# A change to a kernel

A Trainium2 kernel in raw Bass. Each change is traced through the code before it is run; then its result is given, and at the end why.

## The inputs

From the reference program:

~~~python
kernel_name = 'mk_perceiver_d4_seqx_r4_acc3f0'
~~~

The reference program's inputs, by name, type and shape:

~~~text
x: float32 [1, 128, 256]
ctx_768: float32 [1, 12544, 192]
L0_xattn_Wq: float32 [256, 256]
L0_xattn_bq: float32 [256]
L0_xattn_Wk: float32 [192, 256]
L0_xattn_bk: float32 [256]
L0_xattn_Wv: float32 [192, 256]
L0_xattn_bv: float32 [256]
L0_xattn_Wo: float32 [256, 256]
L0_xattn_bo: float32 [256]
L0_attn_Wq: float32 [256, 256]
L0_attn_Wk: float32 [256, 256]
L0_attn_Wv: float32 [256, 256]
L0_attn_Wproj: float32 [256, 256]
L0_attn_lq1: float32 [16]
L0_attn_lk1: float32 [16]
L0_attn_lq2: float32 [16]
L0_attn_lk2: float32 [16]
L0_ffn_w1: float32 [8, 256, 1024]
L0_ffn_b1: float32 [8, 1024]
L0_ffn_w2: float32 [8, 1024, 256]
L0_ffn_b2: float32 [8, 256]
L1_xattn_W_d2v: float32 [256, 192]
L1_xattn_b_d2v: float32 [256]
L1_xattn_W_img: float32 [256, 256]
L1_xattn_b_img: float32 [256]
L1_xattn_W_txt: float32 [256, 256]
L1_xattn_b_txt: float32 [256]
L1_xattn_W_att0: float32 [128, 256]
L1_xattn_b_att0: float32 [128]
L1_xattn_W_att1: float32 [128, 256]
L1_xattn_b_att1: float32 [128]
L1_xattn_W_f1: float32 [1024, 512]
L1_xattn_b_f1: float32 [1024]
L1_xattn_W_f2: float32 [256, 1024]
L1_xattn_b_f2: float32 [256]
L1_attn_W0: float32 [256, 256]
L1_attn_A_init: float32 [256, 8]
L1_attn_B_init: float32 [8, 256]
L1_attn_log_lr: float32 [256]
L1_attn_Wq: float32 [256, 256]
L1_attn_Wk: float32 [256, 256]
L1_attn_Wv: float32 [256, 256]
L1_attn_Wo: float32 [256, 256]
L1_attn_Wg: float32 [256, 256]
L1_attn_ln_g: float32 [256]
L1_attn_ln_b: float32 [256]
L1_attn_ls_g: float32 [256]
L1_ffn_gamma: float32 [256]
L1_ffn_beta: float32 [256]
L1_ffn_w_q: float32 [2048, 256]
L1_ffn_keys: float32 [8, 64, 2, 128]
L1_ffn_key_in: float32 [4096, 256]
L1_ffn_key_out: float32 [4096, 256]
L2_xattn_w_q: float32 [256, 1024]
L2_xattn_w_k: float32 [192, 1024]
L2_xattn_w_v: float32 [192, 1024]
L2_xattn_w_o: float32 [1024, 256]
L2_xattn_b_o: float32 [256]
L2_attn_W_q: float32 [256, 256]
L2_attn_b_q: float32 [256]
L2_attn_W_k: float32 [256, 256]
L2_attn_b_k: float32 [256]
L2_attn_W_v: float32 [256, 256]
L2_attn_b_v: float32 [256]
L2_attn_W_o: float32 [256, 256]
L2_attn_b_o: float32 [256]
L2_ffn_w_router: float32 [256]
L2_ffn_w_block: float32 [256, 256]
L3_xattn_Wq: float32 [256, 256]
L3_xattn_bq: float32 [256]
L3_xattn_Wkv: float32 [512, 192]
L3_xattn_bkv: float32 [512]
L3_xattn_Wo: float32 [256, 256]
L3_xattn_bo: float32 [256]
L3_attn_w_qkv: float32 [256, 3072]
L3_attn_w_out: float32 [1024, 256]
L3_attn_b_out: float32 [256]
L3_ffn_Wq: float32 [16, 256, 64]
L3_ffn_Wk: float32 [16, 256, 64]
L3_ffn_Wv: float32 [16, 8, 256, 64]
L3_ffn_Wo: float32 [16, 8, 64, 256]
L3_ffn_Wsel_v: float32 [16, 8, 256]
L3_ffn_Wsel_o: float32 [16, 8, 256]
L3_ffn_ln1_g: float32 [256]
L3_ffn_ln1_b: float32 [256]
L3_ffn_ln2_g: float32 [256]
L3_ffn_ln2_b: float32 [256]
L3_ffn_W1: float32 [256, 1024]
L3_ffn_b1: float32 [1024]
L3_ffn_W2: float32 [1024, 256]
L3_ffn_b2: float32 [256]
~~~

## The kernel

This version passes the check below. Parts that the changes do not touch are left out, as marked.

~~~python
import numpy as np
import concourse.bass as bass
from concourse import mybir
from contextlib import ExitStack
F32, BF16, F16 = mybir.dt.float32, mybir.dt.bfloat16, mybir.dt.float16
U32, I32 = mybir.dt.uint32, mybir.dt.int32
ALU = mybir.AluOpType
ACT = mybir.ActivationFunctionType
AX = mybir.AxisListType.X
T, C = 128, 256
NKV, CKV = 12544, 192
TILES = NKV // 128
CHUNK = 448
CHUNKS = NKV // CHUNK
RING = 4
PACK = 3 * 128 + CKV + 2
H = 16
# ... lines 18 to 20 left out
LAMBDA_INIT = 0.8 - 0.6 * float(np.exp(-0.3 * 4))
def columns(sizes):
    at, out = 0, {}
    for name, n in sizes:
        out[name] = (at, n)
# ... lines 26 to 32 stand in the diff
            ("b_d2v", 2), ("b_img", 2), ("b_txt", 256), ("b_att0", 1), ("b_att1", 1), ("r_att0", 128),
            ("r_att1", 128), ("b_f1", 1024), ("b_f2", 256)],
    "l1a": [("w0", 512), ("wq", 512), ("wk", 512), ("wv", 512), ("wo", 512), ("wg", 512), ("a", 16), ("b", 256),
            ("loglr", 256), ("lng", 256), ("lnb", 256), ("lsg", 256)],
    "l1f": [("wq", 4096), ("keys", 1024), ("gamma", 2), ("beta", 2)],
# ... lines 38 to 50 stand in the diff
WA_COLS = max(W_AT[k][1] for k in LAYERS[0::2])
WB_COLS = max(W_AT[k][1] for k in LAYERS[1::2])
TERN = 8704 - 4096
WA_COLS = max(WA_COLS, 8704)
assert W_AT["l1a"][1] <= TERN
BIG = NKV * 2
class Steps:
    def __init__(self, eng, name, sems, known, found):
        self.eng, self.name, self.sems, self.known, self.found = eng, name, sems, known, found
# ... lines 60 to 62 left out
    def sig(self, step=None):
        self.n += 1
        if step is not None:
            assert (self.layer, self.name, step) not in self.found, step
            self.found[(self.layer, self.name, step)] = self.n
        return self.sems[(self.layer, self.name)], 1
    def own(self):
        return self.sems[(self.layer, self.name)], self.n
    def at(self, engine, step, layer=None):
        layer = layer or self.layer
        if self.known is not None:
            assert (layer, engine, step) in self.known, (layer, engine, step)
        return self.sems[(layer, engine)], (self.known or {}).get((layer, engine, step), 1)
    def link(self, ins, step=None):
        ins.then_inc(*self.sig(step))
        self.eng.wait_ge(*self.own())
def bc(ap, axis, n):
    v = ap.unsqueeze(axis)
    shape = list(v.shape)
    shape[axis] = n
    return v.broadcast_to(shape)
def heads(ap, h):
    return ap.rearrange("p (h d) -> p h d", h=h)
def program(nc, d, upto, known, found):
    ctx = ExitStack()
    with ctx:
        def sb(name, shape, dt=F32):
            return ctx.enter_context(nc.sbuf_tensor(name, shape, dt))
        def sem(name):
            return ctx.enter_context(nc.semaphore(name))
        sp = act = dve = pe = pool = None
# ... lines 94 to 96 left out
        big = sb("big", [128, BIG])
        x = sb("x", [128, C])
        xn = sb("xn", [128, C])
        xnT = sb("xnT", [128, 2, 128])
        tmp = sb("tmp", [128, C])
        sm = sb("sm", [128, 96])
        ps = ctx.enter_context(nc.psum_tensor("ps", [128, 8, 512], F32))
        psf = ps[:, :, :].rearrange("p b n -> p (b n)")
        bigb = big[:, :].bitcast(BF16)
        def K(name, rows=128):
            a, n = C_AT[name]
            return consts[0:rows, a:a + n]
        ident = K("ident")
        def W(layer, name):
            a, n = W_AT[layer][0][name]
            return (wa if LAYERS.index(layer) % 2 == 0 else wb)[:, a:a + n]
        def Wk(layer, name, k):
            return W(layer, name).rearrange("p (k n) -> p k n", k=k)
        sems = {(l, e): sem(f"{l}_{e}_steps") for l in layers for e in ("pe", "act", "dve", "pool")}
        loaded = {l: sem(f"{l}_weights_loaded") for l in layers}
        consts_loaded, x_loaded, stored = sem("consts_loaded"), sem("x_loaded"), sem("out_stored")
        block = ctx.enter_context(nc.Block())
        def norm_dve(S, src, dst, groups, width, eps, tag, centre=True, col=0):
# ... lines 120 to 133 left out
        def norm_pool(S, groups, tag, col=0):
# ... lines 135 to 138 left out
        def enter_dve(S):
            norm_dve(S, x[:, :], xn[:, :], 1, C, 1e-5, "xn")
            S.eng.wait_ge(*S.at("pe", "xnT"))
            S.link(nc.vector.tensor_copy(xnT[:, :, :], ps[:, 0, 0:256].rearrange("p (c t) -> p c t", c=2)), "xnT")
        def transposes(dst, src, n, w=128):
# ... lines 144 to 146 left out
        def enter_pe(S):
            S.eng.wait_ge(*S.at("dve", "xn"))
            transposes(ps[:, 0, :], xn[:, :], 2).then_inc(*S.sig("xnT"))
            S.eng.wait_ge(*S.at("dve", "xnT"))
        def mm(out, pairs):
            for i, (a, b) in enumerate(pairs):
                last = nc.tensor.matmul(out, a, b, start=(i == 0), stop=(i == len(pairs) - 1))
            return last
        def leave_dve(S, out_ps, bias, also=None):
# ... lines 156 to 168 left out
        def softmax_act(S, s, tag):
            S.eng.wait_ge(*S.at("dve", tag + "_shifted"))
            nc.scalar.activation(s, s, ACT.Exp).then_inc(*S.sig(tag + "_exp"))
        XA = {"l0x": dict(dh=16, nm=2, scale=0.25, clip=True, n=0),
              "l2x": dict(dh=64, nm=8, scale=0.125, clip=False, n=1),
              "l3x": dict(dh=16, nm=2, scale=0.25, clip=False, n=2)}
        chunk_in = [sem(f"ctx_chunk_loaded{i}") for i in range(2)]
        tile_in = [sem(f"ctx_tile_loaded{i}") for i in range(RING)]
        group_in, group_hi, group_lo, group_stored = (sem("tile_group_loaded"), sem("tile_group_hi"),
                                                      sem("tile_group_lo"), sem("tile_group_stored"))
        split_ctx = nc.dram_tensor("split_ctx", (TILES, 2, 128, PACK), F16, kind="Internal").ap()
        cast_done, max_mm_done, max_red_done = sem("ctx_chunk_cast"), sem("max_scores_ready"), sem("max_scores_reduced")
        score_done, clip_done, probs_done, u_done = (sem("scores_ready"), sem("scores_clipped"),
                                                     sem("probs_ready"), sem("probs_used"))
        def area(at, *shape, dt=F32, rows=128):
            n = int(np.prod(shape))
            v = big[0:rows, at:at + n] if dt == F32 else big[:, :].bitcast(dt)[0:rows, 2 * at:2 * at + n]
            if len(shape) == 2:
                v = v.rearrange("p (a b) -> p a b", a=shape[0])
            return v
# ... lines 189 to 191 left out
        G4 = area(5120, 2048, dt=F16, rows=66)
        G2 = area(6144, 2048, rows=66)
# ... lines 194 to 199 left out
        parts = area(13312, RING, 2 * PACK, dt=F16).rearrange("p r (s n) -> p r s n", s=2)
# ... lines 201 to 203 left out
        hi7, lo7 = hl7[:, 0, :].rearrange("p (t n) -> p t n", t=GROUP), hl7[:, 1, :].rearrange("p (t n) -> p t n", t=GROUP)
        P = area(15626, 2, 1024)
        Ph, Pl = area(17674, 2, 1024, dt=F16), area(18698, 2, 1024, dt=F16)
        Mb = area(20096, 2048)
        diag = area(22144, 2048)
# ... lines 209 to 216 stand in the diff
        newmax = sb("newmax", [128, 16])
        cabs = sb("cabs", [128, 4])
        flag = sb("flag", [128, 4])
        def ctx_chunk(which, m):
            src = d["ctxT1"] if which == 0 else d["ctxT2"]
            return src[:, bass.ds(m * CHUNK, CHUNK)]
        def xattn_sp(l):
            n = XA[l]["n"]
            base = n * (CHUNKS // 2) * 32
# ... lines 226 to 252 left out
            if n == 0:
                sp.wait_ge(group_lo, TILES // GROUP)
                store(TILES // GROUP - 1)
                sp.wait_ge(group_stored, TILES // GROUP * 32)
            for half in range(2):
# ... lines 258 to 264 stand in the diff
                if half:
                    sp.wait_ge(u_done, b)
                else:
                    sp.wait_ge(max_mm_done, (n + 1) * CHUNKS * 4)
# ... lines 269 to 275 left out
        def xattn_act(S, l):
            cfg = XA[l]
# ... lines 278 to 282 left out
            def cast(m, u, first):
# ... lines 284 to 291 left out
                else:
                    nc.scalar.activation(c1b[:, u, :], c1[:, u, :], ACT.Copy)
                    nc.scalar.activation(c2b[:, u, :], c2[:, u, :], ACT.Copy).then_inc(cast_done, 1)
# ... lines 295 to 298 left out
            if n == 0:
                act.wait_ge(group_in, 16)
                nc.scalar.activation(hi7, pk7, ACT.Copy).then_inc(group_hi, 1)
            with act.Fori(1, CHUNKS // 2) as i:
                cast(i * 2, 0, False)
                cast(i * 2 + 1, 1, False)
                if n == 0:
# ... lines 306 to 311 stand in the diff
                    if not first:
                        act.wait_ge(u_done, t - 1 + b)
                    if cfg["clip"]:
                        act.wait_ge(clip_done, t + 1 + b)
                        src = P[:, u, :]
                    else:
                        act.wait_ge(score_done, t + 1 + b)
                        src = psf[:, u * 1024:u * 1024 + 1024]
                    nc.scalar.activation(Ph[:, u, :], src, ACT.Exp).then_inc(ph_done, 1)
                    nc.scalar.activation(P[:, u, :], src, ACT.Exp).then_inc(probs_done, 1)
# ... lines 322 to 326 left out
                S.eng.wait_ge(u_done, b + TILES)
                nc.scalar.activation(U1[:, half * 1024:half * 1024 + 1024], psf[:, 2048:3072], ACT.Copy)
                nc.scalar.activation(U2[:, half * 1024:half * 1024 + 1024], psf[0:65, 3072:4096], ACT.Copy
                                     ).then_inc(*S.sig(f"U{half}"))
        def xattn_pe(S, l):
            cfg = XA[l]
            n, nm, dh = cfg["n"], cfg["nm"], cfg["dh"]
            hpc = 128 // dh
            S.eng.wait_ge(loaded[l], 16)
            wq, wkT, wv, wo = Wk(l, "wq", 2), Wk(l, "wkT", nm), Wk(l, "wv", 2), Wk(l, "wo", nm)
# ... lines 337 to 342 stand in the diff
            for g in range(0, 2048, width):
                m = g // (hpc * 128)
                mm(psf[:, g:g + width], [(wkT[:, m, 0:128], Qbd[:, g:g + width])])
                last = mm(psf[:, 2048 + g:2048 + g + width], [(wkT[:, m, 128:256], Qbd[:, g:g + width])])
# ... lines 347 to 350 left out
            last.then_inc(*S.sig("G2"))
# ... lines 352 to 364 left out
            maxes(0, 0, True)
            maxes(1, 1, False)
            with pe.Fori(1, CHUNKS // 2) as i:
                maxes(i * 2, 0, False)
# ... lines 369 to 375 stand in the diff
            last.then_inc(*S.sig("maxrow"))
            S.eng.wait_ge(*S.at("dve", "maxrow"))
            def uses(r):
                return len(range(r, TILES, RING))
            def scores(t, u, r, turn):
                b = (2 * n + half) * TILES
                pe.wait_ge(tile_in[r], turn * 16 + 16 + (2 * n + half) * uses(r) * 16)
                hi, lo = parts[:, r, 0, :], parts[:, r, 1, :]
# ... lines 384 to 389 left out
                last.then_inc(score_done, 1)
            def gather(t, u, r, stop=False):
                b = (2 * n + half) * TILES
                hi, lo = parts[:, r, 0, :], parts[:, r, 1, :]
                def add(bank, rows, lhsT, rhs, stop=False):
                    return nc.tensor.matmul(ps[0:rows, bank, :], lhsT, rhs, start=False, stop=stop,
                                            skip_group_check=True)
                halves = [(g, slice(g * 512, g * 512 + 512)) for g in range(2)]
                pe.wait_ge(ph_done, t + 1 + b)
                for g, s in halves:
                    add(4 + g, 128, hi[:, 384:512], Ph[:, u, s])
                    add(4 + g, 128, lo[:, 384:512], Ph[:, u, s])
                    add(6 + g, 65, hi[:, 512:577], Ph[:, u, s])
                    add(6 + g, 65, lo[:, 512:577], Ph[:, u, s])
                pe.wait_ge(lo_done, t + 1 + b)
                for g, s in halves:
# ... lines 406 to 412 stand in the diff
                    pe.wait_ge(probs_done, b)
                for g in range(4):
                    nc.tensor.matmul(ps[:, 4 + g, :], zeros[:, 0:128], zeros[:, :], start=True, stop=False,
                                     skip_group_check=True)
                scores(0, 0, 0, 0)
                scores(1, 1, 1, 0)
                with pe.Fori(0, TILES // RING) as i:
                    for k in range(RING):
                        gather(i * RING + k, k % 2, k)
                        scores(i * RING + (k + 2), k % 2, (k + 2) % RING, i + (k + 2) // RING)
                gather(TILES - 2, 0, (TILES - 2) % RING)
                gather(TILES - 1, 1, (TILES - 1) % RING, True)
# ... lines 425 to 431 stand in the diff
            if cfg["clip"]:
                S.eng.wait_ge(*S.at("dve", "CK"))
                for h in range(H):
                    a = 512 + h * wvh
# ... lines 436 to 443 left out
        def rest(eng, t, u, b):
            eng.wait_ge(probs_done, t + 1 + b)
            eng.tensor_tensor(Pl[:, u, :], P[:, u, :], Ph[:, u, :], ALU.subtract).then_inc(lo_done, 1)
        def xattn_dve(S, l):
            cfg = XA[l]
# ... lines 449 to 454 stand in the diff
                    S.link(nc.vector.tensor_scalar(qT[:, m * 128:m * 128 + 128], src, W(l, "bq")[:, m:m + 1], scale,
                                                   ALU.add, ALU.mult))
                else:
                    S.link(nc.vector.tensor_scalar(qT[:, m * 128:m * 128 + 128], src, scale, None, ALU.mult))
# ... lines 459 to 467 left out
            S.eng.wait_ge(*S.at("pe", "G2"))
# ... lines 469 to 499 left out
            if cfg["clip"]:
                S.link(nc.vector.tensor_scalar(runmax[:, :], runmax[:, :], -1.0e4, 1.0e4, ALU.max, ALU.min))
            if n == 0:
                dve.wait_ge(group_stored, TILES // GROUP * 32)
# ... lines 504 to 539 stand in the diff
                S.link(nc.vector.tensor_scalar(CK2, K("ones", 65), flag[0:65, 1:2], None, ALU.mult), "CK")
            S.eng.wait_ge(*S.at("pe", "o"))
            wvh = dh + 1
            per = 512 // wvh
            for h0 in range(0, H, per):
# ... lines 545 to 565 left out
        ph_done, lo_done = sem("probs_hi_ready"), sem("probs_lo_ready")
        run_done, clip1_done, abs_steps = sem("running_max_updated"), sem("scores_bounded"), sem("absmax_steps")
        zeros = sb("zeros", [128, 512])
# ... lines 569 to 584 left out
        def project_pe(S, src, n, w, name="out"):
# ... lines 586 to 661 left out
        expert_in = [sem(f"expert_loaded{i}") for i in range(2)]
        up_done, biased_done, gelu_done, down_done, y_done = (sem("expert_up"), sem("expert_biased"),
                                                              sem("expert_gelu"), sem("expert_down"), sem("expert_y"))
# ... lines 665 to 698 left out
        def l0f_dve(S):
            S.eng.wait_ge(loaded["l0f"], 16)
            def expert(e, u):
# ... lines 702 to 706 left out
                nc.vector.tensor_tensor(yT[:, :, bass.ds(e * TE, TE)], heads(ps[:, 2 + u, 0:2 * TE], 2),
                                        bc(W("l0f", "b2")[:, bass.ds(e * 2, 2)], 2, TE), ALU.add).then_inc(y_done, 1)
# ... lines 709 to 721 left out
        at = 0
# ... lines 723 to 754 left out
        bit_in = [sem(f"l1x_chunk_loaded{i}") for i in range(2)]
        bs = {(p, e): sem(f"l1x_{p}_{e}") for p in ("pv0", "pv1") for e in ("pe", "act", "dve")}
# ... lines 757 to 759 left out
        stage_sem = {x: sem("l1x_" + x) for x in ("ctx_rounded", "ctx_cast", "vis_product", "vis_out", "max_taken",
                                                   "vis_rounded", "features_cast", "img_product", "img_out",
                                                   "kv_product", "kv_out", "score_product", "score_out", "score_max")}
        max_found = sem("l1x_max_found")
        def stage(x, p, m):
            return stage_sem[x], m + (1 + STAGE_BASE.get((p, x), 0))
        def slots(engine, *order):
            most = max(lag for _, lag in order)
            def slot(s, odd):
                for fn, lag in order:
                    if not isinstance(s, int) or 0 <= s + lag < CHUNKS:
                        fn(s + lag, (odd + lag) % 2)
# ... lines 772 to 789 left out
        def quantise(S, dst, src, j, step=None):
# ... lines 791 to 795 left out
        def per_chunk(engine, fn, start=1, n=CHUNKS):
# ... lines 797 to 813 left out
        def l1x_act(S):
# ... lines 815 to 856 left out
            for a in range(2):
# ... lines 858 to 860 left out
                def kv_out(m, u):
                    act.wait_ge(*stage("kv_product", kp, m))
                    if later(m):
                        act.wait_ge(*stage("score_product", kp, m - 2))
                    nc.scalar.activation(kvT[:, u, :], ps[:, u, 0:CHUNK], ACT.Identity, bias=bias,
                                         scale=osc[:, 3 + a:4 + a]).then_inc(stage_sem["kv_out"], 1)
# ... lines 867 to 884 left out
        def l1x_pe(S):
# ... lines 886 to 918 left out
            for a in range(2):
# ... lines 920 to 925 left out
                def kv_product(m, u):
                    if later(m):
                        pe.wait_ge(*stage("kv_out", kp, m - 2))
                    mm(ps[:, u, 0:CHUNK], [(w[:, c, :], qs[:, c, bass.ds(m * CHUNK, CHUNK)]) for c in range(2)]
                       ).then_inc(stage_sem["kv_product"], 1)
# ... lines 931 to 937 left out
                nc.tensor.matmul(ps[:, 4, :], zeros[:, 0:128], zeros[:, :], start=True, stop=False,
                                 skip_group_check=True)
# ... lines 940 to 1177 left out
        rows = area(5520, 4, 256)
        dots = area(6544, 64)
        prod = area(6608, 1024)
        acc = area(7632, 256)
# ... lines 1182 to 1282 left out
        def l1f_pool(S):
# ... lines 1284 to 1286 left out
            for ph, table in enumerate(("l1f_key_in", "l1f_key_out")):
                b = ph * HK
                with pool.Fori(0, HK // 4) as i:
                    for u in range(4):
                        pool.wait_ge(gidx, i * 4 + (u + 1 + b))
                        pool.wait_ge(filled, 2)
                        nc.gpsimd.indirect_dma_start(
                            rows[:, u, :], None, d[table][:, :],
                            bass.IndirectOffsetOnAxis(ap=idxc[:, u:u + 1], axis=0)).then_inc(grow_[u], 16)
# ... lines 1296 to 1298 left out
        def l2a_pe(S):
            l = "l2a"
            wq, wk, wv, wo = (Wk(l, k, 2) for k in ("wq", "wk", "wv", "wo"))
# ... lines 1302 to 1306 left out
            mm(ps[:, 3, 0:256], [(xnT[:, c, :], wv[:, c, :]) for c in range(2)]).then_inc(*S.sig("qkv"))
# ... lines 1308 to 1327 left out
            S.link(nc.vector.tensor_tensor(Vt, ps[:, 3, 0:256], W(l, "bv"), ALU.add))
# ... lines 1329 to 1348 left out
        def l2f_pe(S):
            S.eng.wait_ge(loaded["l2f"], 16)
            mm(ps[:, 1, 0:256], [(xnT[:, c, :], Wk("l2f", "w", 2)[:, c, :]) for c in range(2)]).then_inc(*S.sig("w"))
            S.eng.wait_ge(*S.at("dve", "sd"))
            mm(ps[:, 2, 0:128], [(K("ones"), sd)]).then_inc(*S.sig("row"))
# ... lines 1354 to 1356 left out
        def l2f_dve(S):
# ... lines 1358 to 1361 left out
            S.eng.wait_ge(*S.at("pe", "row"))
# ... lines 1363 to 1366 left out
            S.link(nc.vector.tensor_tensor(cmp1, cmp1, K("gt"), ALU.mult))
# ... lines 1368 to 1411 left out
            S.link(nc.vector.tensor_tensor(heads(cx, 8), heads(psf[:, 1024:2048], 8), bc(K("bd64"), 1, 8), ALU.mult), "cx")
# ... lines 1413 to 1435 left out
        head_in = [sem(f"head_weights_loaded{i}") for i in range(2)]
        hv_done, hv_mul, hv_sum, ho_mul, ho_T, ho_copy, ho_done = (
            sem("head_values"), sem("head_values_gated"), sem("head_values_summed"), sem("head_out_gated"),
            sem("head_out_transposed"), sem("head_out_copied"), sem("head_out_added"))
# ... lines 1440 to 1466 left out
        def l3f_pe(S):
            l = "l3f"
            wq, wk, sel, w1, w2 = Wk(l, "wq", 2), Wk(l, "wk", 2), Wk(l, "sel", 2), Wk(l, "w1", 2), Wk(l, "w2", 8)
# ... lines 1470 to 1473 left out
            mm(ps[:, 1, 0:256], [(xnT[:, c, :], sel[:, c, :]) for c in range(2)]).then_inc(*S.sig("qk"))
# ... lines 1475 to 1500 left out
            nc.tensor.matmul(ps[:, 4, 0:256], zeros[:, 0:128], zeros[:, 0:256], start=True, stop=False,
                             skip_group_check=True)
            def out(h, u, stop=False):
# ... lines 1504 to 1507 left out
                for k in range(4):
                    last = nc.tensor.matmul(ps[:, 4, 0:256], gvT[:, u, k * 128:k * 128 + 128],
                                            wst[:, u, k * 256:k * 256 + 256], start=False, stop=stop and k == 3,
                                            skip_group_check=True)
# ... lines 1512 to 1526 left out
        def l3f_dve(S):
# ... lines 1528 to 1536 left out
            e4 = geq.rearrange("p (h e j) -> p h e j", h=32, e=8)
# ... lines 1538 to 1581 left out
            def out(h, u, first):
                if not first:
                    dve.wait_ge(ho_T, h - 1)
                nc.vector.tensor_tensor(heads(gv[:, u, :], 8), bc(o4[:, bass.ds(h * 64, 64)], 1, 8),
                                        bc(gs[:, bass.ds(128 + h * 8, 8)], 2, 64), ALU.mult).then_inc(ho_mul, 1)
# ... lines 1587 to 1612 left out
        def l3f_act(S):
            S.eng.wait_ge(*S.at("pe", "qk"))
            nc.scalar.activation(gs, ps[:, 1, 0:256], ACT.Exp, scale=-1.0).then_inc(*S.sig("sel"))
# ... lines 1616 to 1624 left out
        DVE = dict(l0x=lambda S: xattn_dve(S, "l0x"), l2x=lambda S: xattn_dve(S, "l2x"),
                   l3x=lambda S: xattn_dve(S, "l3x"), l0a=l0a_dve, l0f=l0f_dve, l1x=l1x_dve, l1a=l1a_dve,
                   l1f=l1f_dve, l2a=l2a_dve, l2f=l2f_dve, l3a=l3a_dve, l3f=l3f_dve)
        SCAL = dict(l0x=lambda S: xattn_act(S, "l0x"), l2x=lambda S: xattn_act(S, "l2x"),
                    l3x=lambda S: xattn_act(S, "l3x"), l0a=l0a_act, l0f=l0f_act, l1x=l1x_act, l1a=l1a_act,
                    l1f=l1f_act, l2a=l2a_act, l2f=l2f_act, l3a=l3a_act, l3f=l3f_act)
        POOL = dict(l0x=lambda S: xattn_pool(S, "l0x"), l2x=lambda S: xattn_pool(S, "l2x"), l3x=lambda S: xattn_pool(S, "l3x"), l0a=l0a_pool, l1x=l1x_pool, l1a=l1a_pool, l1f=l1f_pool, l3f=l3f_pool)
        def xattn_pool(S, l):
            if XA[l]["n"] == 0:
# ... lines 1634 to 1644 stand in the diff
            nc.gpsimd.partition_all_reduce(flag[:, 3:4], flag[:, 2:3], 128, bass.bass_isa.ReduceOp.max
                                           ).then_inc(*S.sig("nan"))
        filled = sem("constants_filled")
        SPS = Steps(None, "sp", sems, known, found)
        DVE_S = SPS
# ... lines 1650 to 1657 left out
        def _(eng):
# ... lines 1659 to 1683 left out
        def _(eng):
# ... lines 1685 to 1687 left out
            nc.vector.memset(zeros[:, :], 0.0).then_inc(filled, 1)
# ... lines 1689 to 1696 left out
        def _(eng):
# ... lines 1698 to 1707 left out
        def _(eng):
# ... lines 1709 to 1716 left out
        def _(eng):
# ... lines 1718 to 1725 left out
def chunks(w):
    w = np.asarray(w)
    k = -(-w.shape[0] // 128)
    p = np.zeros((k * 128, w.shape[1]), w.dtype)
    p[:w.shape[0]] = w
    return p.reshape(k, 128, -1).transpose(1, 0, 2).reshape(128, -1)
def column(b):
    return np.asarray(b).reshape(-1, 128).T
def row(b):
    b = np.asarray(b).reshape(1, -1)
    return np.broadcast_to(b, (128, b.shape[1]))
def constants():
# ... lines 1738 to 1743 left out
    selm = np.zeros((128, 66), np.float32)
    selm[:, 64:] = -1
    parts = dict(
        ident=np.eye(128), ones=np.ones((128, 128)), selm=selm, causal=(i[None, :] <= i[:, None]),
# ... lines 1748 to 1753 stand in the diff
        keep=(i == 65)[:, None], less=np.where(i == 65, -1.0, 1.0)[:, None],
        tri8=np.broadcast_to((e8[None, :] < e8[:, None]).reshape(1, 64), (128, 64)))
    return np.concatenate([np.asarray(parts[n], np.float32) for n, _ in CONST_PARTS], axis=1)
def value_weights(wv, bv, dh):
    wv, bv = np.asarray(wv), np.asarray(bv)
    o = np.zeros((CKV + 1, H, dh + 1), wv.dtype)
    o[:CKV, :, :dh] = wv.reshape(CKV, H, dh)
# ... lines 1761 to 1773 stand in the diff
                    lk=row(np.concatenate([g("L0_attn_lk1"), g("L0_attn_lk2")])))
    if layer == "l0f":
        return dict(b1=column(g("L0_ffn_b1")), b2=column(g("L0_ffn_b2")))
    if layer == "l1x":
# ... lines 1778 to 1782 left out
    if layer == "l1a":
        p = "L1_attn_"
        return dict(w0=chunks(g(p + "W0")), wq=chunks(g(p + "Wq").T), wk=chunks(g(p + "Wk").T),
                    wv=chunks(g(p + "Wv").T), wo=chunks(g(p + "Wo").T), wg=chunks(g(p + "Wg").T),
# ... lines 1787 to 1790 left out
        return dict(wq=chunks(g("L1_ffn_w_q").T), keys=keys.transpose(1, 0, 2).reshape(128, -1),
                    gamma=column(g("L1_ffn_gamma")), beta=column(g("L1_ffn_beta")))
    if layer == "l2x":
        p = "L2_xattn_"
        none = np.zeros((1024,), np.float32)
        return dict(wq=chunks(g(p + "w_q")), wkT=cross(g(p + "w_k").T, none),
                    wv=chunks(value_weights(g(p + "w_v"), none, 64)), wo=chunks(g(p + "w_o")), bo=row(g(p + "b_o")))
    if layer == "l2a":
        p = "L2_attn_"
        return dict(wq=chunks(g(p + "W_q")), wk=chunks(g(p + "W_k")), wv=chunks(g(p + "W_v")), wo=chunks(g(p + "W_o")),
                    bq=column(g(p + "b_q")), bk=column(g(p + "b_k")), bv=row(g(p + "b_v")), bo=row(g(p + "b_o")))
    if layer == "l2f":
        return dict(wr=row(g("L2_ffn_w_router")), w=chunks(g("L2_ffn_w_block")))
    if layer == "l3x":
        p = "L3_xattn_"
        wkv = g(p + "Wkv").reshape(16, 2, 16, CKV)
        bkv = g(p + "bkv").reshape(16, 2, 16)
# ... lines 1808 to 1814 stand in the diff
    flat = lambda w: w.transpose(1, 0, 2).reshape(256, -1)
    sel = np.concatenate([g(p + "Wsel_v").reshape(128, 256), g(p + "Wsel_o").reshape(128, 256)]).T
    return dict(wq=chunks(flat(g(p + "Wq"))), wk=chunks(flat(g(p + "Wk"))), sel=chunks(sel), w1=chunks(g(p + "W1")),
                w2=chunks(g(p + "W2")), b1=column(g(p + "b1")), b2=row(g(p + "b2")), g1=row(g(p + "ln1_g")),
                n1=row(g(p + "ln1_b")), g2=row(g(p + "ln2_g")), n2=row(g(p + "ln2_b")))
def arrays_of(a, upto):
# ... lines 1821 to 1824 left out
    rest = ctxT[128:192].reshape(64, TILES, 128).transpose(1, 0, 2)
# ... lines 1826 to 1834 left out
    for l in LAYERS[:upto]:
        parts = weights(a, l)
# ... lines 1837 to 1851 left out
    for _ in range(2):
# ... lines 1853 to 1858 left out
~~~

## The check

Each version is built for the chip and then run in the instruction-level simulator with its race detector on. The run must end, and the outputs must be finite and agree with the reference within bounds. A version can fail by a data race, a semaphore race, a deadlock, NaN or inf, wrong values, a read of memory that it has not written, or a refusal by the build. The simulator fills memory that was never written with NaN and refuses most reads of bytes that still belong to an earlier tile. The race detector takes semaphore waits and drains, with what follows from them, as order. Queue order serves between TensorE's matmuls and transposes, except in the row-tile case below; on another engine it does not order a compute instruction's write after an earlier compute instruction's read, whatever the distance. It also counts as data races, when nothing orders them, two engines on one PSUM bank and 32-partition quadrant, reads included; two matmuls from different row tiles of one tiling mode into one bank and quadrant; and two Pool instructions in which different Q7 cores both read or both write the same 16 partitions, the cores being counted from each operand's start partition. A wait on an engine's compute instruction covers its earlier compute instructions. Most reads of SBUF or PSUM bytes last written under another tensor's name are refused, padding included.

## Change 1, to the kernel above

~~~diff
--- before.py
+++ after.py
@@ -26,7 +26,8 @@
         at += n
     return out, at
 W_PARTS = {
-    "l0x": [("wq", 512), ("wkT", 2 * 322), ("wv", 2 * 16 * 17), ("wo", 512), ("bq", 2), ("bo", 256)],
+    "l0x": [("wq", 512), ("wkT", 2 * 322), ("wv", 2 * 16 * 17), ("wo", 512), ("bq", 2), ("bo", 256),
+            ("wkv", 3 * 768), ("wq2", 1024), ("bq2", 4)],
     "l0a": [("wq", 512), ("wk", 512), ("wv", 512), ("wo", 512), ("lq", 32), ("lk", 32)],
     "l0f": [("b1", 64), ("b2", 16)],
     "l1x": [("d2v", 512), ("img", 512), ("txt", 512), ("att0", 256), ("att1", 256), ("f1", 4096), ("f2", 2048),
@@ -38,13 +39,14 @@
     "l2x": [("wq", 2048), ("wkT", 8 * 322), ("wv", 2 * 16 * 65), ("wo", 2048), ("bo", 256)],
     "l2a": [("wq", 512), ("wk", 512), ("wv", 512), ("wo", 512), ("bq", 2), ("bk", 2), ("bv", 256), ("bo", 256)],
     "l2f": [("wr", 256), ("w", 512)],
-    "l3x": [("wq", 512), ("wkT", 2 * 322), ("wv", 2 * 16 * 17), ("wo", 512), ("bq", 2), ("bo", 256)],
+    "l3x": [("wq", 512), ("wkT", 2 * 322), ("wv", 2 * 16 * 17), ("wo", 512), ("bq", 2), ("bo", 256),
+            ("wkv", 3 * 768), ("wq2", 1024), ("bq2", 4)],
     "l3a": [("wqkv", 6144), ("wo", 2048), ("bo", 256)],
     "l3f": [("wq", 2048), ("wk", 2048), ("sel", 512), ("w1", 2048), ("w2", 2048), ("b1", 8), ("b2", 256),
             ("g1", 256), ("n1", 256), ("g2", 256), ("n2", 256)],
 }
 CONST_PARTS = [("ident", 128), ("ones", 128), ("selm", 66), ("causal", 128), ("neg30", 128), ("neg10", 128),
-               ("lt", 128), ("gt", 128), ("bd64", 128), ("hm16", 8), ("hm64", 2), ("cos8", 8), ("sin8", 8),
+               ("lt", 128), ("gt", 128), ("bd64", 128), ("hm16", 8), ("hm64", 2), ("hm32", 4), ("lorow", 1), ("pick", 64), ("cos8", 8), ("sin8", 8),
                ("cos16", 16), ("sin16", 16), ("pos", 1), ("iota8", 8), ("tri8", 64), ("keep", 1), ("less", 1)]
 W_AT = {k: columns(v) for k, v in W_PARTS.items()}
 C_AT, C_COLS = columns(CONST_PARTS)
@@ -209,8 +211,37 @@
         att_o = area(22144, 1024)
         att_oT = area(23168, 1024)
         mean_o = area(24192, 256)
-        CK = area(16000, 128)
-        CK2 = area(16128, 128, rows=65)
+        CK = area(0, 128)
+        CK2 = area(128, 128, rows=65)
+        QA, QB = area(9216, 2048, dt=F16), area(10240, 2048, dt=F16)
+        Q32 = area(6144, 2048)
+        q32 = area(12800, 512)
+        w1h, w1l, w3_, w4_ = (area(11264 + 384 * i, 768, dt=F16) for i in range(4))
+        P4 = area(2048, RING, 1024)
+        KT4 = area(8192, RING, 256, dt=F16)
+        VV4 = area(8704, RING, 256, dt=F16)
+        khi = area(19722, 2, 256, dt=F16)
+        Lacc = area(22144, 2048)
+        U16 = area(15626, 2048)
+        kv_product_done, kv_cast_done, kv_ready = sem("tile_kv_product"), sem("tile_kv_cast"), sem("tile_kv_ready")
+        shifted_done, lsum_done = sem("scores_shifted"), sem("probs_summed")
+        def tile_slots(engine, *order):
+            most = max(lag for _, lag in order)
+            def slot(s, k):
+                for fn, lag in order:
+                    if not isinstance(s, int) or 0 <= s + lag < TILES:
+                        fn(s + lag, (k + lag) % RING)
+            for s in range(-most, RING):
+                slot(s, s % RING)
+            turns = (TILES - most) // RING
+            with engine.Fori(1, turns) as i:
+                for k in range(RING):
+                    slot(i * RING + k, k)
+            for s in range(turns * RING, TILES):
+                slot(s, s % RING)
+        def after(engine, semaphore, t, back, base):
+            if not isinstance(t, int) or t >= back:
+                engine.wait_ge(semaphore, t + (base + 1 - back))
         qT = att_oT
         sumc = sb("sumc", [128, 2 * CHUNKS])
         runmax = sb("runmax", [128, 16])
@@ -258,7 +289,10 @@
                 b = (2 * n + half) * TILES
                 def tile(t, u, first):
                     if not first:
-                        sp.wait_ge(u_done, t - RING + 1 + b)
+                        if XA[l]["dh"] == 16:
+                            sp.wait_ge(kv_product_done, t - RING + 1 + (n + half) * TILES)
+                        else:
+                            sp.wait_ge(u_done, t - RING + 1 + b)
                     sp.dma_start(parts[:, u, :, :],
                                  split_ctx[bass.ds(t, 1), :, :, :].rearrange("o s p n -> p (o s) n")
                                  ).then_inc(tile_in[u], 16)
@@ -306,6 +340,29 @@
                     act.wait_ge(group_in, i * 16 + 16)
                     act.wait_ge(group_stored, i * 32)
                     nc.scalar.activation(hi7, pk7, ACT.Copy).then_inc(group_hi, 1)
+            if cfg["dh"] == 16:
+                for half in range(2):
+                    b, b16 = (2 * n + half) * TILES, (n + half) * TILES
+                    def probs16(t, r):
+                        u = r % 2
+                        act.wait_ge(shifted_done, t + (1 + b16))
+                        after(act, u_done, t, 2, b)
+                        nc.scalar.activation(Ph[:, u, :], P4[:, r, :], ACT.Exp).then_inc(ph_done, 1)
+                        act.wait_ge(ph_done, t + (1 + b))
+                        nc.scalar.activation(P4[:, r, :], P4[:, r, :], ACT.Exp).then_inc(probs_done, 1)
+                    def kv_cast(t, r):
+                        u = r % 2
+                        act.wait_ge(kv_product_done, t + (1 + b16))
+                        after(act, kv_ready, t, 2, b16)
+                        after(act, u_done, t, RING, b)
+                        nc.scalar.activation(khi[:, u, :], ps[:, 6 + u, 0:256], ACT.Copy)
+                        nc.scalar.activation(heads(VV4[:, r, :], 2)[:, :, 0:64], heads(ps[:, 6 + u, 256:384], 2), ACT.Copy
+                                             ).then_inc(kv_cast_done, 1)
+                    tile_slots(act, (probs16, 1), (kv_cast, 4))
+                    S.eng.wait_ge(u_done, b + TILES)
+                    nc.scalar.activation(U16[:, half * 1024:half * 1024 + 1024], psf[:, 2048:3072], ACT.Copy
+                                         ).then_inc(*S.sig(f"U{half}"))
+                return
             for half in range(2):
                 b = (2 * n + half) * TILES
                 def probs(t, u, first):
@@ -337,6 +394,11 @@
             for m in range(nm):
                 last = mm(psf[:, 512 + m * 128:512 + m * 128 + 128],
                           [(wq[:, c, m * 128:m * 128 + 128], xnT[:, c, :]) for c in range(2)])
+            if dh == 16:
+                wq2 = Wk(l, "wq2", 2)
+                for m in range(4):
+                    last = mm(psf[:, 1024 + m * 128:1152 + m * 128],
+                              [(wq2[:, c, m * 128:m * 128 + 128], xnT[:, c, :]) for c in range(2)])
             last.then_inc(*S.sig("q"))
             S.eng.wait_ge(*S.at("dve", "Qbd"))
             width = min(hpc * 128, 512)
@@ -369,7 +431,7 @@
                 maxes(i * 2 + 1, 1, False)
             S.eng.wait_ge(*S.at("dve", "diag"))
             for g in range(4):
-                if cfg["clip"]:
+                if dh == 16:
                     last = mm(psf[:, g * 512:g * 512 + 512], [(K("ones"), diag[:, g * 512:g * 512 + 512])])
                 else:
                     last = mm(psf[0:66, g * 512:g * 512 + 512], [(K("selm"), diag[:, g * 512:g * 512 + 512])])
@@ -406,7 +468,45 @@
                     add(4 + g, 128, hi[:, 384:512], Pl[:, u, s], stop)
                     last = add(6 + g, 65, hi[:, 512:577], Pl[:, u, s], stop)
                 last.then_inc(u_done, 1)
-            for half in range(2):
+            for half in range(2) if dh == 16 else ():
+                b, b16 = (2 * n + half) * TILES, (n + half) * TILES
+                def kv_product(t, r):
+                    turn16 = (t - r) * (16 // RING) if not isinstance(t, int) else t // RING * 16
+                    pe.wait_ge(tile_in[r], turn16 + (16 + (2 * n + half) * uses(r) * 16))
+                    after(pe, kv_ready, t, 2, b16)
+                    hi, lo = parts[:, r, 0, :], parts[:, r, 1, :]
+                    for m in range(2):
+                        c = slice((2 * half + m) * 128, (2 * half + m) * 128 + 128)
+                        mm(ps[:, 6 + r % 2, m * 128:m * 128 + 128],
+                           [(w1h[:, c], hi[:, 0:128]), (w1l[:, c], hi[:, 0:128]), (w1h[:, c], lo[:, 0:128]),
+                            (w3_[:, c], hi[:, 128:256]), (w4_[0:66, c], lo[0:66, 256:384])])
+                    c = slice(512 + half * 128, 640 + half * 128)
+                    mm(ps[:, 6 + r % 2, 256:384],
+                       [(hi[:, 0:128], w1h[:, c]), (hi[:, 0:128], w1l[:, c]), (lo[:, 0:128], w1h[:, c]),
+                        (hi[:, 128:256], w3_[:, c]), (lo[0:66, 256:384], w4_[0:66, c])]).then_inc(kv_product_done, 1)
+                def scores16(t, r):
+                    pe.wait_ge(kv_ready, t + (1 + b16))
+                    after(pe, shifted_done, t, 2, b16)
+                    for m in range(2):
+                        kt = KT4[:, r, m * 128:m * 128 + 128]
+                        c = slice((2 * half + m) * 512, (2 * half + m) * 512 + 512)
+                        last = mm(ps[:, 2 * (r % 2) + m, :], [(kt, QA[:, c]), (kt, QB[:, c])])
+                    last.then_inc(score_done, 1)
+                def gather16(t, r):
+                    for rhs, ready in ((Ph, ph_done), (Pl, lo_done)):
+                        pe.wait_ge(ready, t + (1 + b))
+                        for m in range(2):
+                            last = nc.tensor.matmul(ps[:, 4 + m, :], VV4[:, r, m * 128:m * 128 + 128],
+                                                    rhs[:, r % 2, m * 512:m * 512 + 512], start=False, stop=False,
+                                                    skip_group_check=True)
+                    last.then_inc(u_done, 1)
+                if half:
+                    S.eng.wait_ge(*S.at("act", "U0"))
+                for g in range(2):
+                    nc.tensor.matmul(ps[:, 4 + g, :], zeros[:, 0:128], zeros[:, :], start=True, stop=False,
+                                     skip_group_check=True)
+                tile_slots(pe, (kv_product, 4), (gather16, 0), (scores16, 3))
+            for half in range(2) if dh != 16 else ():
                 b = (2 * n + half) * TILES
                 if half:
                     S.eng.wait_ge(*S.at("act", "U0"))
@@ -425,7 +525,13 @@
             S.eng.wait_ge(*S.at("act", "U1"))
             wvh = dh + 1
             per = 512 // wvh
-            for h in range(H):
+            if dh == 16:
+                pe.wait_ge(lsum_done, (n + 2) * TILES)
+                for h in range(H):
+                    c = slice(h * 128, h * 128 + 128)
+                    mm(psf[:, h * wvh:h * wvh + 16], [(U16[:, c], K("pick")[:, h % 4 * 16:h % 4 * 16 + 16])])
+                    last = mm(psf[:, h * wvh + 16:h * wvh + 17], [(Lacc[:, c], K("ones")[:, 0:1])])
+            for h in range(H) if dh != 16 else ():
                 a = (h // per) * 512 + (h % per) * wvh
                 last = mm(psf[:, a:a + wvh], [(U1[:, h * 128:h * 128 + 128], wv[:, 0, h * wvh:h * wvh + wvh]),
                                               (U2[:, h * 128:h * 128 + 128], wv[0:65, 1, h * wvh:h * wvh + wvh])])
@@ -449,6 +555,24 @@
             n, nm, dh, scale = cfg["n"], cfg["nm"], cfg["dh"], cfg["scale"]
             hpc = 128 // dh
             S.eng.wait_ge(*S.at("pe", "q"))
+            if dh == 16:
+                for m in range(4):
+                    S.link(nc.vector.tensor_scalar(q32[:, m * 128:m * 128 + 128], psf[:, 1024 + m * 128:1152 + m * 128],
+                                                   W(l, "bq2")[:, m:m + 1], scale, ALU.add, ALU.mult))
+                    S.link(nc.vector.tensor_tensor(heads(Q32[:, m * 512:m * 512 + 512], 4),
+                                                   bc(q32[:, m * 128:m * 128 + 128], 1, 4), bc(K("hm32"), 2, 128),
+                                                   ALU.mult))
+                S.link(nc.vector.tensor_copy(QA, Q32))
+                S.link(nc.vector.tensor_tensor(QB, Q32, QA, ALU.subtract))
+                wkv = Wk(l, "wkv", 3)
+                S.link(nc.vector.tensor_copy(w1h, wkv[:, 0, :]))
+                S.link(nc.vector.tensor_tensor(w1l, wkv[:, 0, :], w1h, ALU.subtract))
+                S.link(nc.vector.tensor_copy(w3_, wkv[:, 1, :]))
+                S.link(nc.vector.tensor_tensor(w3_[64:128, :], wkv[64:128, 1, :], w3_[64:128, :], ALU.subtract))
+                S.link(nc.vector.tensor_copy(w4_[0:66, :], wkv[0:66, 2, :]))
+                S.link(nc.vector.tensor_scalar(Q32[0:66, 0:768], wkv[0:66, 2, :], K("keep", 66), None, ALU.mult))
+                S.link(nc.vector.scalar_tensor_tensor(w4_[0:66, :], w4_[0:66, :], K("less", 66), Q32[0:66, 0:768],
+                                                      ALU.mult, ALU.add))
             for m in range(nm):
                 src = psf[:, 512 + m * 128:512 + m * 128 + 128]
                 if "bq" in W_AT[l][0]:
@@ -504,36 +628,41 @@
             S.link(nc.vector.tensor_tensor(heads(diag, H), bc(ident, 1, H), bc(runmax[:, :], 2, 128), ALU.mult),
                    "diag")
             S.eng.wait_ge(*S.at("pe", "maxrow"))
-            if cfg["clip"]:
+            if dh == 16:
                 S.link(nc.vector.tensor_copy(Mb, psf[:, 0:2048]))
+                S.link(nc.vector.memset(Lacc, 0.0), "maxrow")
+                for half in range(2):
+                    b, b16 = (2 * n + half) * TILES, (n + half) * TILES
+                    def kv_parts(t, r):
+                        u = r % 2
+                        dve.wait_ge(kv_cast_done, t + (1 + b16))
+                        nc.vector.scalar_tensor_tensor(KT4[:, r, :], khi[:, u, :], K("lorow"), ps[:, 6 + u, 0:256],
+                                                       ALU.mult, ALU.add)
+                        v = heads(VV4[:, r, :], 2)
+                        nc.vector.tensor_tensor(v[:, :, 64:128], heads(ps[:, 6 + u, 256:384], 2), v[:, :, 0:64],
+                                                ALU.subtract).then_inc(kv_ready, 1)
+                    def shift(t, r):
+                        dve.wait_ge(score_done, t + (1 + b))
+                        after(dve, lsum_done, t, RING, b16)
+                        src = psf[:, r % 2 * 1024:r % 2 * 1024 + 1024]
+                        if cfg["clip"]:
+                            nc.vector.tensor_scalar(P4[:, r, :], src, -1.0e4, 1.0e4, ALU.max, ALU.min
+                                                    ).then_inc(clip1_done, 1)
+                            dve.wait_ge(clip1_done, t + (1 + b))
+                            src = P4[:, r, :]
+                        nc.vector.tensor_tensor(P4[:, r, :], src, Mb[:, half * 1024:half * 1024 + 1024], ALU.subtract
+                                                ).then_inc(shifted_done, 1)
+                    tile_slots(dve, (kv_parts, 3), (shift, 2))
             else:
                 S.link(nc.vector.tensor_tensor(G2[64:66, :], G2[64:66, :], psf[64:66, 0:2048], ALU.add))
-            S.link(nc.vector.tensor_copy(G4, G2))
-            S.link(nc.vector.tensor_scalar(G2, G2, K("keep", 66), None, ALU.mult))
-            S.link(nc.vector.scalar_tensor_tensor(G4, G4, K("less", 66), G2, ALU.mult, ALU.add), "maxrow")
-            if not cfg["clip"]:
+                S.link(nc.vector.tensor_copy(G4, G2))
+                S.link(nc.vector.tensor_scalar(G2, G2, K("keep", 66), None, ALU.mult))
+                S.link(nc.vector.scalar_tensor_tensor(G4, G4, K("less", 66), G2, ALU.mult, ALU.add), "maxrow")
                 for half in range(2):
                     with dve.Fori(0, TILES // 2) as i:
                         rest(dve, i * 2, 0, (2 * n + half) * TILES)
                         rest(dve, i * 2 + 1, 1, (2 * n + half) * TILES)
-            else:
-                for half in range(2):
-                    b = (2 * n + half) * TILES
-                    def clip(t, u, first):
-                        dve.wait_ge(score_done, t + 1 + b)
-                        if not first:
-                            dve.wait_ge(lo_done, t - 1 + b)
-                        nc.vector.tensor_scalar(P[:, u, :], psf[:, u * 1024:u * 1024 + 1024], -1.0e4, 1.0e4,
-                                                ALU.max, ALU.min).then_inc(clip1_done, 1)
-                        dve.wait_ge(clip1_done, t + 1 + b)
-                        nc.vector.tensor_tensor(P[:, u, :], P[:, u, :], Mb[:, half * 1024:half * 1024 + 1024],
-                                                ALU.subtract).then_inc(clip_done, 1)
-                    clip(0, 0, True)
-                    clip(1, 1, True)
-                    with dve.Fori(1, TILES // 2) as i:
-                        clip(i * 2, 0, False)
-                        clip(i * 2 + 1, 1, False)
-                S.eng.wait_ge(u_done, 2 * TILES)
+            if cfg["clip"]:
                 S.link(nc.vector.tensor_reduce(flag[:, 0:1], sumc[:, 0:2 * CHUNKS:2], AX, ALU.add))
                 S.link(nc.vector.tensor_reduce(flag[0:65, 1:2], sumc[0:65, 1:2 * CHUNKS:2], AX, ALU.add))
                 S.link(nc.vector.tensor_scalar(CK, K("ones"), flag[:, 0:1], None, ALU.mult))
@@ -1634,11 +1763,18 @@
                 with pool.Fori(0, TILES // GROUP) as i:
                     pool.wait_ge(group_hi, i + 1)
                     nc.gpsimd.tensor_tensor(lo7, pk7, hi7, ALU.subtract).then_inc(group_lo, 1)
+            n = XA[l]["n"]
+            for half in range(2) if XA[l]["dh"] == 16 else ():
+                b, b16 = (2 * n + half) * TILES, (n + half) * TILES
+                def sums(t, r):
+                    pool.wait_ge(probs_done, t + (1 + b))
+                    nc.gpsimd.tensor_tensor(Pl[:, r % 2, :], P4[:, r, :], Ph[:, r % 2, :], ALU.subtract
+                                            ).then_inc(lo_done, 1)
+                    after(pool, lsum_done, t, 1, b16)
+                    acc = Lacc[:, half * 1024:half * 1024 + 1024]
+                    nc.gpsimd.tensor_tensor(acc, acc, P4[:, r, :], ALU.add).then_inc(lsum_done, 1)
+                tile_slots(pool, (sums, 1))
             if XA[l]["clip"]:
-                for half in range(2):
-                    with pool.Fori(0, TILES // 2) as i:
-                        rest(pool, i * 2, 0, (2 * XA[l]["n"] + half) * TILES)
-                        rest(pool, i * 2 + 1, 1, (2 * XA[l]["n"] + half) * TILES)
                 nan_pool(S)
         def nan_pool(S):
             S.eng.wait_ge(*S.at("dve", "nan"))
@@ -1748,6 +1884,8 @@
         neg30=np.where(i[None, :] <= i[:, None], 0.0, -1e30), neg10=np.where(i[None, :] <= i[:, None], 0.0, -1e10),
         lt=(i[:, None] < i[None, :]), gt=(i[None, :] < i[:, None]), bd64=(i[:, None] // 64 == i[None, :] // 64),
         hm16=(i[:, None] // 16 == e8[None, :]), hm64=(i[:, None] // 64 == np.arange(2)[None, :]),
+        hm32=(i[:, None] // 32 == np.arange(4)[None, :]), lorow=np.where(i % 32 >= 16, -1.0, 0.0)[:, None],
+        pick=(i[:, None] % 64 == np.arange(64)[None, :]),
         cos8=np.cos(f8), sin8=np.sin(f8), cos16=np.cos(f16), sin16=np.sin(f16),
         pos=(1.0 / (1.0 + 0.1 * np.log(np.arange(1, T + 1, dtype=np.float32))))[:, None],
         iota8=np.broadcast_to(e8, (128, 8)),
@@ -1761,13 +1899,22 @@
     o[CKV, :, :dh] = bv.reshape(H, dh)
     o[CKV, :, dh] = 1
     return o.reshape(CKV + 1, -1)
+def twice(w):
+    return np.repeat(w.reshape(*w.shape[:-1], H, 1, 16), 2, axis=-2).reshape(*w.shape[:-1], 512)
+def key_value_weights(wk, bk, wv, bv):
+    w = np.concatenate([twice(wk), wv], axis=1)
+    b = np.concatenate([twice(bk), bv])[None]
+    last = np.concatenate([w[128:], b, b, np.zeros((62, 768), w.dtype)])
+    return np.concatenate([w[:128], np.concatenate([w[128:], w[128:]]), last], axis=1)
 def weights(a, layer):
     g = lambda n: np.asarray(a[n])
     cross = lambda wkT, bk: chunks(np.concatenate([wkT, wkT[:, 128:], wkT[:, 128:], bk[:, None], bk[:, None]], axis=1))
     if layer == "l0x":
         return dict(wq=chunks(g("L0_xattn_Wq")), wkT=cross(g("L0_xattn_Wk").T, g("L0_xattn_bk")),
                     wv=chunks(value_weights(g("L0_xattn_Wv"), g("L0_xattn_bv"), 16)), wo=chunks(g("L0_xattn_Wo")),
-                    bq=column(g("L0_xattn_bq")), bo=row(g("L0_xattn_bo")))
+                    bq=column(g("L0_xattn_bq")), bo=row(g("L0_xattn_bo")),
+                    wkv=key_value_weights(g("L0_xattn_Wk"), g("L0_xattn_bk"), g("L0_xattn_Wv"), g("L0_xattn_bv")),
+                    wq2=chunks(twice(g("L0_xattn_Wq"))), bq2=column(twice(g("L0_xattn_bq"))))
     if layer == "l0a":
         return dict(wq=chunks(g("L0_attn_Wq").T), wk=chunks(g("L0_attn_Wk").T), wv=chunks(g("L0_attn_Wv").T),
                     wo=chunks(g("L0_attn_Wproj").T), lq=row(np.concatenate([g("L0_attn_lq1"), g("L0_attn_lq2")])),
@@ -1808,7 +1955,9 @@
         wk, wv = wkv[:, 0].reshape(256, CKV), wkv[:, 1].reshape(256, CKV)
         return dict(wq=chunks(g(p + "Wq").T), wkT=cross(wk, bkv[:, 0].reshape(-1)),
                     wv=chunks(value_weights(wv.T, bkv[:, 1].reshape(-1), 16)), wo=chunks(g(p + "Wo").T),
-                    bq=column(g(p + "bq")), bo=row(g(p + "bo")))
+                    bq=column(g(p + "bq")), bo=row(g(p + "bo")),
+                    wkv=key_value_weights(wk.T, bkv[:, 0].reshape(-1), wv.T, bkv[:, 1].reshape(-1)),
+                    wq2=chunks(twice(g(p + "Wq").T)), bq2=column(twice(g(p + "bq"))))
     if layer == "l3a":
         return dict(wqkv=chunks(g("L3_attn_w_qkv")), wo=chunks(g("L3_attn_w_out")), bo=row(g("L3_attn_b_out")))
     p = "L3_ffn_"
~~~

### Trace

1. The hunks in order.
- W_PARTS: `l0x` and `l3x` gain `wkv` 2304, `wq2` 1024, `bq2` 4.
- CONST_PARTS: `hm32` 4, `lorow` 1, `pick` 64.
- Areas of `big`: CK and CK2 to 0..256; new QA, QB, Q32, q32, w1h..w4_, P4, KT4, VV4, khi, Lacc, U16; five semaphores; `tile_slots` and `after`.
- SP: a ring slot of `parts` is freed by `kv_product_done`.
- ACT: `probs16`, `kv_cast`, a U16 copy.
- PE: a second q projection (bank 2), `kv_product` (banks 6, 7), `scores16` (0..3), `gather16` (4, 5), a final pick and sum.
- DVE: builds the operands, then runs `kv_parts` and `shift`; the old clip loop goes with its `u_done` wait.
- Pool: `sums` writes Pl and accumulates into Lacc.
- Host: new constants and weights.

2. Space. `l0x` is now 2470 + 3332 = 5802 columns, under the 9008 of `WA_COLS`. `l3x` has odd index 9 and also 5802 columns, under the 9992 of `l3f`. Constants grow by 69 columns, 276 bytes. No refusal for space is visible.

3. Map of `big`: P4 2048..6144, Q32 6144..8192, KT4 8192..8704, VV4 ..9216, QA ..10240, QB ..11264, four weight pieces ..12800, q32 ..13312. `parts` starts at 13312 and ends at 15624, U16 takes 15626..17674, Ph ..18698, Pl ..19722, khi ..19978, Mb from 20096, Lacc 22144..24192 over `diag`. The new areas do not collide in the main loop. Lacc's memset follows `wait_ge(*S.at("pe", "maxrow"))`, so the reads of `diag` are over. Owners of 0..2048 and 8192..13312 in the max phase are in left-out lines.

4. Arithmetic. `twice` gives 16 heads × 32 rows, and `hm32` keeps one head per 32. KT4 = khi·lorow + product holds hi in rows i%32<16 and the remainder in the others. Both meet the same q, so QA and QB give the whole product. VV4 has 64 hi and 64 remainder columns per m; `pick` with i%64 adds them. Lacc times ones sums the tokens. The output at h*17 stays inside bank 0 (272 columns). How bias enters through `lo[0:66, 256:384]` depends on host packing that is left out.

5. Do the slots cover 98 tiles? PE: most 4, turns 94//4 = 23. The Python prologue runs s = -4..3, Fori i = 1..22 runs s = 4..91 (kv_product to 95), and the tail 92..97 gives products 96 and 97. DVE: most 3, turns 23, and the tail finishes tile 97. Pool: most 1, turns 24, s = 4..95, tail to t = 97. For i = 1, k = 0 kv_product has t = 8, r = 0, turn16 = 32, wait 48: the third load. Counts close.

6. Deadlock? PE slot s runs product(s+4), gather(s), scores(s+3). Scores(s+3) needs kv_parts(s+3) of DVE slot s, which needs kv_cast(s+3) of ACT slot s-1, which needs product(s+3) and gather(s-1), both in PE slot s-1. Gather(s) needs probs(s), ACT slot s-1, hence shift(s), DVE slot s-2, hence scores(s), PE slot s-3. At the start scores(0) needs only product, cast and parts of tile 0. No cycle.

7. Bases. The five new semaphores count only in n = 0 and n = 2, so b16 is 0, 98, 196, 294; the final PE wait (n+2)·98 gives 196 and 392, which match. `score_done`, `ph_done`, `lo_done`, `u_done` keep (2n+half)·98.

8. PSUM inside a half. Banks 6/7: product(t) waits `kv_ready` of t-2, and DVE reads only after `kv_cast_done`, so ACT and DVE never read one bank together. Banks 0..3: scores(t) waits `shifted_done` of t-2. Banks 4/5: the U copy waits for all of `u_done`, and PE re-zeroes after U0. These close.

9. SBUF rings inside a half. KT4 and VV4: kv_cast(t) waits `u_done` of t-4, and kv_parts follows it. khi waits `kv_ready` of t-2. Ph waits `u_done` of t-2, which implies `lo_done` of t-2. Pl is written after `probs_done(t)`, ordered behind gather t-2. P4: shift(t) waits `lsum_done` of t-4. All are ordered for t ≥ 4.

10. At the change of half, `after` issues nothing for small integer t: `if not isinstance(t, int) or t >= back`. Does each buffer have another order there? PE half 1 starts after U0; ACT issues U0 after `wait_ge(u_done, b + TILES)`, u_done = 98. Gather(97) waits ph_done and lo_done = 98. ACT had waited shifted_done = 98, covering kv_parts(97). So khi, KT4, VV4, Ph, Pl and the banks are safe.

11. P4 has one more reader, on Pool. `sums` issues the subtraction with `.then_inc(lo_done, 1)` first, then `tensor_tensor(acc, acc, P4[:, r, :], ALU.add).then_inc(lsum_done, 1)`. Tile 97 has r = 1. lo_done = 98 covers Pool work up to the subtraction of tile 97, including the sums of tiles 94, 95 and 96 (slots 2, 3, 0). It does not cover the sum of tile 97, which comes after it and reads `P4[:, 1, :]`.

12. What does half-1 shift(1) wait for? `dve.wait_ge(score_done, 1 + 1 + 98)`, i.e. 100; then `after(dve, lsum_done, 1, RING, 98)` with t = 1 < 4, so nothing. Score_done = 100 comes from PE after U0, carrying Pool knowledge only to lo_done = 98. DVE's own last lsum wait in half 0, at shift(97), was 97 + (0+1-4) = 94. It then writes `P4[:, 1, :]` (with the clip in l0x).

13. Might a Pool instruction of half 1 close it? Pool's lo of half-1 tile 0 would cover sum(97), but its first PE waiter is gather16(0) in slot 0. Scores16(1) stands in slot -2 and kv_product(1) in -3. ACT probs16(0) waits for `shifted_done`, with no u_done wait. SP waits u_done 98 for half 1. The only other lsum_done waiters are Pool itself and the PE wait of 196 after both halves. No path runs from sum(97) to the DVE write.

14. Remaining places. Sum(0) of half 1 uses other columns of Lacc, so its missing wait is harmless. CK after the loop writes 0..256, outside the printed main-loop areas. U16 in half 0 covers old P bytes, which this path does not use.

15. Forecast. The unordered pair is Pool's read of `P4[:, 1, :]` for tile 97 in half 0 of l0x against DVE's write of that slot in half 1, tile 1; l3x repeats it. The DMA, scores and U0 between them make wrong numbers unlikely, but only semaphore waits and drains, with what follows from them, count as order between two engines, and none connects the two. No printed line points to an earlier failure; left-out area owners keep some doubt. A data race is expected.

Verdict before the run: it fails with a data race (chance of passing: 9 in 100).

### Result

The version failed with a data race.

~~~text
RaceCondition: Single-core race (core 0)
WRITE(big) without proper synchronization with prior op READ(big) which is Pool instruction #216, but this WRITE is only synchronized with Pool instructions through #215.
Prior Instruction I-9209 :  PL TensorTensor wait:S[probs_summed]>=97 out=[dt.float32@big_set+22144:[[25088, 128], [1, 1024]]] in=[dt.float32@big_set+22144:[[25088, 128], [1, 1024]], dt.float32@big_set+3072:[[25088, 128], [1, 1024]]] op=AluOpType.add  update:S[probs_summed]++1
Current Instruction I-1046 : DVE TensorScalarPtr wait:S[scores_ready]>=100 out=[dt.float32@big_set+3072:[[25088, 128], [1, 1024]]] in=[dt.float32@ps_set+1024:[[4096, 128], [1, 1024]], -10000, 10000] op0=AluOpType.max reverse0=False op1=AluOpType.min reverse1=False apply_transpose=False is_tensor_scalar_addr=False is_scalar_tensor_tensor=False is_tensor_tensor_scan=False negate_second_output=False  update:S[scores_bounded]++1
~~~

## Trying a fix

Steps 10 to 13 found it. In the message, probs_summed>=97 marks Pool #216 as the sum of tile 97, reading big+3072, which is P4 slot 1; scores_ready>=100 marks I-1046 as the DVE clip of tile 1 in half 1. DVE needs a wait for 98 sums there.

~~~diff
--- before.py
+++ after.py
@@ -653,4 +653,6 @@
                         nc.vector.tensor_tensor(P4[:, r, :], src, Mb[:, half * 1024:half * 1024 + 1024], ALU.subtract
                                                 ).then_inc(shifted_done, 1)
+                    if half:
+                        dve.wait_ge(lsum_done, b16)
                     tile_slots(dve, (kv_parts, 3), (shift, 2))
             else:
~~~

At half 1 b16 is 98 in l0x and 294 in l3x, so DVE starts only after every sum of the earlier half, covering all four P4 slots. Those sums need nothing from half 1, so no deadlock arises, and the next sum's increment follows this wait through shifted_done. The other buffers have orders at the half change. Some doubt stays over the later pick stage and l3x, neither of which this run reached, and over left-out owners of big. Chance of passing: 84 in 100.

The patched version passed the check.

The run confirms the race and the cure: with 98 sums waited for in l0x and 294 in l3x, the whole kernel passes the check, though the patched version was not run on a chip. The wait stands before the whole half, so `kv_parts` of tiles 0, 1 and 2 and `shift` of tile 0 give up their possible overlap with the sum of tile 97, where only `shift` of tile 1 needed it. No other printed place needs mending.

## Why change 1 failed

The deciding rule comes from the check: only semaphore waits and drains order two engines, and a wait on an engine's compute instruction covers that instruction and the engine's earlier compute instructions, so a signal on Pool's subtraction says nothing of the add behind it.

The passing kernel had no such add. Pool's last read of `P` was the subtraction in `rest`, which the chain through `lo_done` covers.

The Trainium skill's architecture page calls unsynchronised access by parallel engines a real hazard, so the missing order exists on a chip too.

The trace in hindsight. Steps 11 and 12 decided it, and step 13 then ruled out the detours.

Steps 3 and 4 rested on left-out lines for the earlier owners of `big` and the host packing. The patched version settles both for the simulator, as it keeps the areas and the packing. Step 15's "make wrong numbers unlikely" is a guess about timing. Its repeat in l3x was never seen as a race, since the failing run stopped in l0x and the patched version has the wait there as well.

To carry over. When a ring's reuse wait is skipped for the first tiles of a repeated pass, take for each slot the last tile that used it in the previous pass and check that the chain into the new pass covers each engine's last use of the slot, not merely an earlier signal from that engine.
